# A change to a kernel

A Trainium2 kernel in raw Bass. Each change is traced through the code before it is run; then its result is given, and at the end why.

## The kernel

This version passes the check below. Parts that the changes do not touch are left out, as marked.

~~~python
from contextlib import ExitStack
import numpy as np
import concourse.bass as bass
from concourse import mybir
F32 = mybir.dt.float32
BF16 = mybir.dt.bfloat16
F32R = mybir.dt.float32r
I32 = mybir.dt.int32
ALU = mybir.AluOpType
ACT = mybir.ActivationFunctionType
AX_X = mybir.AxisListType.X
P = 128
B, T, D = 2, 1024, 256
KB = D // P
NT = T // P
HALF = 512
NC = T // HALF
TPC = HALF // P
TWO = NT // 2
# ... lines 20 to 24 left out
NG = HEADS // GH
RANK = 8
LR = 4 * RANK * D
LCH = 1024
NLCH = LR // LCH
GCOL = 32
QTOK = T // (P // GCOL)
LG = LCH // (P // GCOL)
# ... lines 33 to 53 left out
NCB = 28
NCOND = NCB * P
LEVELS = T.bit_length() - 1
GROUPS = (("shift_a", "gamma"), ("shift_ff", "scale_c", "f1_scale", "f2_scale"))
PU, PM, P1, P2, P3 = range(0, 10, 2)
NPAR = 10
VC = dict(norm1=0, norm2=2, ln3_g=4, ln3_b=6, q_b=8, k_b=10, q3_b=12, k3_b=14, D=16, b1=18, mb1=26,
          lam_re=34, lam_im=35, log_step=36)
NVC = 37
BV, BP, MB2, BV3, BP3, B20 = range(6)
GA, GF, S3, B3 = range(4)
# ... lines 65 to 67 left out
def mlps(layer, turn, between, after):
    order, ups = [(turn, 0)], 0
    for d in range(B * NTILE):
        more = list(between.get(d, []))
        while ups < min(B * NTILE, d + 1 + LAG + max(0, 2 - d % NF if d else 0)):
            order += more[:1] + [(f"u{layer}", ups)]
            more = more[1:]
            if ups == NTILE - 1:
                order.append((turn, 1))
            ups += 1
        order += more + [(f"d{layer}", d)] + after.get(d, [])
    return order
# ... lines 80 to 89 stand in the diff
          ("att", 1), ("ws", 2), ("az", 1)]
SECOND = mlps(1, "n2", {0: [None, ("pr", 1), ("pn", 1)]},
# ... lines 92 to 95 left out
SCHED = [x for x in SCHED if x]
# ... lines 97 to 121 left out
SCHED += [(part, TWO + j) for j in range(TWO // NC, TWO) for part in ("p3a", "p3")] + [("st", NC + 1), ("end", 1), ("eh", NC + 1)]
def turned(b, stage):
# ... lines 124 to 130 stand in the diff
    return [("o", NT - 3), ("t", NT - 1)] if stage == "az" else [("o", NT - 2), ("o", NT - 1)]
def y0_tiles(stage):
    return range(TWO // NC) if stage == "ya" else range(TWO // NC, TWO)
def act_jobs(stage, b):
    if stage in ("n0", "m", "n1", "n2", "x2", "n3"):
        return turned(b, stage)
    if stage in ("ma", "mb"):
# ... lines 138 to 143 stand in the diff
    if stage in ("wt", "wv"):
# ... lines 145 to 147 left out
    if stage in ("att", "az", "ao"):
        jobs = []
# ... lines 150 to 162 left out
    if stage in ("a1", "a2"):
        return [(b, stage)]
    if stage == "f2":
        return [(b, "f2", j) for j in range(TWO)]
    return []
# ... lines 168 to 175 stand in the diff
    if stage == "p3a":
        return [(b // TWO, "p3", b % TWO)]
    if stage in ("hd", "hx"):
        return [(b, stage)]
    if stage in ("d0", "d1"):
# ... lines 181 to 183 left out
    return [(b, "y0", j) for j in y0_tiles(stage)] if stage in ("ya", "y0") else []
# ... lines 185 to 191 left out
def number(jobs_of):
    jobs = [j for stage, b in SCHED for j in jobs_of(stage, b)]
    return {j: n for n, j in enumerate(jobs)}
def order(*stages):
    return {x: n for n, x in enumerate(x for x in SCHED if x[0] in stages)}
# ... lines 197 to 203 stand in the diff
def build(nc, I, out):
    AJ, DJ, SJ, MJ = number(act_jobs), number(dve_jobs), number(split_jobs), number(max_jobs)
# ... lines 206 to 211 stand in the diff
            return ctx.enter_context(nc.sbuf_tensor(name, shape, dt))
        def sem(name):
            return ctx.enter_context(nc.semaphore(name))
        with ExitStack() as halves:
            def half(name, n):
                return halves.enter_context(nc.sbuf_tensor(name, [P, n], F32R))
# ... lines 218 to 221 left out
        with ExitStack() as rounded:
            def at(name, start, shape):
                n = int(np.prod(shape[1:]))
                with ExitStack() as room:
                    if start:
                        room.enter_context(nc.sbuf_tensor(f"BEFORE_{name}", [P, start], F32))
                    return room.enter_context(nc.sbuf_tensor(name, shape, F32R))
# ... lines 229 to 240 left out
        R = sb("R", [P, 20736])
        X = sb("X", [P, B, NT, D])
        XN = sb("XN", [P, B, NT, D])
# ... lines 244 to 248 left out
        BA = sb("BA", [P, 2, KB, P])
# ... lines 250 to 252 left out
        BC = sb("BC", [P, 6, D])
        GB = sb("GB", [P, B, 4, D])
        BG = sb("BG", [P, B, D])
        VEC = sb("VEC", [P, NVC])
        PAR = sb("PAR", [P, B, NPAR * KB])
        LA = sb("LA", [P, B, 2, KB, RANK])
        LB = sb("LB", [P, B, 2, D])
        ident = sb("ident", [P, P])
# ... lines 261 to 263 left out
        RST = sb("RST", [P, B, NT])
# ... lines 265 to 267 left out
        SM = sb("SM", [P, B, NT])
        RSM = sb("RSM", [P, B, NT])
        RVEC = sb("RVEC", [P, 1])
        SG = sb("SG", [P, 2])
        TM = sb("TM", [P, 28])
        TI = sb("TI", [P, 1], I32)
        CTX = sb("CTX", [P, KB, GCOL])
        ADC = sb("ADC", [P, KB, B])
        ADS = sb("ADS", [P, 10])
        COLB = sb("COLB", [P, NCB, B])
        NB = sb("NB", [P, B, NT])
# ... lines 279 to 289 left out
        WQF = WQ3[:, :, :, :].rearrange("p a k d -> p (a k d)")
# ... lines 291 to 297 left out
        ROWS = R[0:B, 8192:8192 + NCOND]
# ... lines 299 to 303 left out
        CTXB = WAF[:, 6 * D:6 * D + B * KB * P].rearrange("p (b k m) -> p b k m", b=B, k=KB)
# ... lines 305 to 311 stand in the diff
        WRAP = ANG[:, 2, 0, :]
        TRIG = ANG[:, 3]
        ZB = [[R[:, 8192 + (3 * b + i) * T:8192 + (3 * b + i + 1) * T] for i in range(3)] for b in range(B)]
        W2L = R[:, 16640:16640 + 4096].rearrange("p (s k n) -> p s k n", s=2, k=KB)
        LRO = WQF[:, 512:512 + 2 * LG].rearrange("p (s n) -> p s n", s=2)
# ... lines 317 to 338 left out
        PA = ctx.enter_context(nc.psum_tensor("PA", [P, 4, HALF], F32))
        PD = ctx.enter_context(nc.psum_tensor("PD", [P, 4, HALF], F32))
# ... lines 341 to 349 left out
        s_win = [sem("cond_weights_in0"), sem("cond_weights_in1"), sem("cond_weights_in2")]
        s_l1in = sem("adapter_first_weights_in")
        s_bin = sem("broadcast_rows_in")
# ... lines 353 to 361 left out
        s_ctxb = sem("cond_columns_repeated")
        s_rowf = sem("cond_rows_full")
        s_rowe = sem("cond_rows_copied")
        s_cbf = sem("bias_columns_full")
# ... lines 366 to 375 stand in the diff
        s_ada = sem("ada_rows_ready")
# ... lines 377 to 380 left out
        s_bx = sem("state_maps_ready")
        s_par = sem("params_ready")
# ... lines 383 to 388 left out
        s_lrst = [sem("adapter_rows_spread0"), sem("adapter_rows_spread1")]
        s_vp = sem("v_padding_ready")
        s_afull = sem("act_bank_full")
        s_aev = sem("act_bank_evacuated")
        s_aevd = sem("act_bank_evacuated_by_dve")
        s_dfull = sem("dve_bank_full")
        s_dev = sem("dve_bank_evacuated")
        s_dstep = sem("dve_step")
        s_gstep = sem("pool_step")
        s_stats = sem("stats_ready")
        s_rstd = sem("rstd_ready")
        s_xn = sem("xn_ready")
# ... lines 401 to 441 left out
        def evacuated(e, *job):
            by_dve, n = AE[AJ[job]]
            e.wait_ge((s_aev, s_aevd)[by_dve], n)
# ... lines 445 to 464 left out
        def run(engine_stages):
            for stage, b in SCHED:
                if stage in engine_stages:
                    engine_stages[stage](b)
        block = ctx.enter_context(nc.Block())
        @block.sync
        def _(sp):
# ... lines 472 to 494 left out
            sp.dma_start(CT[:, :, :], I["ct"]).then_inc(s_bin, 16)
            sp.dma_start(BC[:, :, :], I["bc"].partition_broadcast(P)).then_inc(s_bin, 16)
# ... lines 497 to 502 left out
            sp.dma_start(LN3.rearrange("p (s d) -> p s d", s=2), I["lnrow"][3:5].partition_broadcast(P)).then_inc(s_gin, 16)
# ... lines 504 to 510 stand in the diff
                    sp.dma_start(W12[:, 0].rearrange("p (k n) -> p k n", k=KB), kp(I["w1_0"])).then_inc(s_w1in[0], 16)
# ... lines 512 to 518 stand in the diff
                        if which < 2:
# ... lines 520 to 525 left out
                        sp.dma_start(dst, src).then_inc(s_lrst[i % 2], 16)
# ... lines 527 to 598 left out
        def _(po):
# ... lines 600 to 610 left out
            i.then_inc(s_ctxb, 1)
            cnt = [0]
            def link(i):
# ... lines 614 to 619 stand in the diff
                    t = slice(h * TPC, (h + 1) * TPC)
# ... lines 621 to 627 left out
                    po.tensor_tensor(RST[:, b, t], ve_, MHALF[:, t], ALU.pow).then_inc(s_rstd, 1)
# ... lines 629 to 633 left out
            def prebias_in_mlp(layer, row):
                def f(part):
                    b, i = divmod(part, NTILE)
                    c, f_ = divmod(i, NF)
                    if 2 <= f_ < 2 + TPC:
# ... lines 639 to 647 stand in the diff
                    link(po.tensor_tensor(RST[:, b, t], VE[:, b, t], MHALF[:, t], ALU.pow))
                    po.tensor_tensor(NB[:, b, t], NB[:, b, t], RST[:, b, t], ALU.mult).then_inc(s_rstd, 1)
            def ada_rstd(_):
                po.wait_ge(s_ada_st, 1)
# ... lines 652 to 660 stand in the diff
                    link(po.tensor_tensor(CTXB[:, b].rearrange("p k m -> p (k m)"), GB[:, b, S3, :], LN3[:, D:2 * D], ALU.mult))
                    po.tensor_tensor(GB[:, b, S3, :], GB[:, b, S3, :], LN3[:, 0:D], ALU.mult)
                    link(po.tensor_tensor(GB[:, b, B3, :], GB[:, b, B3, :], CTXB[:, b].rearrange("p k m -> p (k m)"), ALU.add))
                po.sem_inc(s_last, 1)
            def normed(stage, eps, rms=False):
                return lambda b: rstd(stage, b, eps, rms)
# ... lines 667 to 671 left out
            def bu(part):
# ... lines 673 to 712 left out
            def step(n):
# ... lines 714 to 725 stand in the diff
        @block.scalar
        def _(act):
            act.wait_ge(s_ang, 1)
            act.activation(TRIG, ARG, ACT.Sin).then_inc(s_trig, 1)
            def hidden_rows(i):
# ... lines 731 to 762 stand in the diff
                while AE[seen[0]][0]:
                    seen[0] += 1
                assert n == seen[0], (job, n, seen)
                seen[0] += 1
                act.wait_ge(s_afull, n + 1)
                return PA[:, n % 4, :]
            def full_bank(*job):
# ... lines 770 to 775 stand in the diff
                n = SJ[job]
# ... lines 777 to 779 left out
            def high_weights(n):
                layer, w = divmod(n, 2)
                if layer == 0:
                    act.wait_ge(s_dfull, DJ[(w, "y0", TWO - 1)] + 1)
# ... lines 784 to 786 left out
                act.activation(WH[layer][w], W12[:, w], ACT.Copy).then_inc(s_whigh, 1)
            def modulated_tile(stage, p, layer):
                def f(b):
                    if stage == "ma":
                        act.wait_ge(s_par, 2)
                    for job in act_jobs(stage, b):
                        q = p * KB + job[3]
                        dst = tile_to_split(layer, job)
                        act.activation(dst, bank(*job), ACT.Identity,
                                       bias=PAR[:, b, q + KB:q + KB + 1], scale=PAR[:, b, q:q + 1]).then_inc(s_aev, 1)
# ... lines 797 to 802 stand in the diff
                            act.activation(XT[:, b, k, h * HALF:(h + 1) * HALF], bank(b, stage, h, k), ACT.Identity,
                                           bias=PAR[:, b, q + KB:q + KB + 1], scale=PAR[:, b, q:q + 1]).then_inc(s_aev, 1)
                return f
            def copied(stage, dst, func=ACT.Copy):
                def f(b):
                    for h in range(NC):
                        for k in range(KB):
                            act.activation(dst(b)[:, k, h * HALF:(h + 1) * HALF], bank(b, stage, h, k), func).then_inc(s_aev, 1)
                return f
            def hidden(stage, func, bias, layer):
                def f(part):
                    for b, tag, c, f_ in act_jobs(stage, part):
                        dst = tile_to_split(layer, (b, tag, c, f_))
                        act.activation(dst, bank(b, tag, c, f_), func, bias=vec(bias, f_)).then_inc(s_aev, 1)
# ... lines 817 to 832 left out
                def f(b):
                    for kind, t in attention(stage):
                        if kind == "s":
                            probs(b, t)
                        elif kind == "t":
                            probs_turned(b, t)
# ... lines 839 to 846 left out
                def f(b):
                    act.activation(Y8[:, s, :], bank(b, tag)[:, 0:QTOK], ACT.Copy).then_inc(s_aev, 1)
# ... lines 849 to 853 left out
            def copy_heads_out(m):
# ... lines 855 to 857 left out
                act.activation(UOS[m % 2], PA[:, 3, :], ACT.Copy).then_inc(s_uo, 1)
            def step(n):
                m, kt = divmod(n, NT)
                if n == 0:
                    act.wait_ge(s_afull, AJ[(1, "f2", TWO - 1)] + 1)
                if n >= 2:
                    act.wait_ge(s_pv, n - 1)
                for j in range(GH):
# ... lines 866 to 868 left out
                    act.wait_ge(s_efull, e + 1)
# ... lines 870 to 876 stand in the diff
                 "qk": qk, "att": att("att"), "az": att("az"), "x2": copied("x2", lambda b: X2T[b]), "a1": rank_rows("a1", 0), "a2": rank_rows("a2", 1),
# ... lines 878 to 880 left out
        def _(pe):
            def row_columns(o, row):
# ... lines 883 to 900 stand in the diff
                return m
# ... lines 902 to 932 stand in the diff
                    row_columns(abank(0, "ad", 0), TR[1]).then_inc(s_afull, 1)
                elif i == 1:
# ... lines 935 to 939 left out
                    m.then_inc(s_afull, 1)
                else:
                    pe.wait_ge(s_gelu, 1)
# ... lines 943 to 949 stand in the diff
                seen[0] += 1
                if hold[kind]:
                    hold[kind]()
                    hold[kind] = None
                if n >= 4:
                    if kind == "a":
                        evacuated(pe, *AORDER[n - 4])
                    else:
                        pe.wait_ge(ev, n - 3)
                return ps[0:rows_, n % 4, :]
            def abank(*job, rows_=P):
                return bank("a", AJ, sa, PA, None, job, rows_)
            def dbank(*job, rows_=P):
                return bank("d", DJ, sd, PD, s_dev, job, rows_)
            def turn(stage, src, norm=None):
                def f(b):
                    for job in act_jobs(stage, b):
# ... lines 967 to 975 stand in the diff
                        for t in range(TPC):
                            m = pe.transpose(o[:, t * P:(t + 1) * P], src(b)[:, h * TPC + t, k * P:(k + 1) * P], ident[:, :])
                        m.then_inc(s_afull, 1)
# ... lines 979 to 984 left out
            def xt_ready(b, stage, h):
                evacuated(pe, b, stage, h, KB - 1)
# ... lines 987 to 1000 stand in the diff
            def y0(stage):
# ... lines 1002 to 1018 left out
                def f(part):
                    pe.wait_ge(s_wh, 2 * layer + 1)
                    for b, tag, c, f_ in act_jobs(stage, part):
                        pe.wait_ge(s_split, SJ[(b, src, c, KB - 1)] + 1)
                        o = abank(b, tag, c, f_)
                        terms = [(k, w, x) for k in range(KB) for w, x in TERMS]
                        for n, (k, w, x) in enumerate(terms):
                            m = pe.matmul(o, parts[w][:, k, f_ * P:(f_ + 1) * P], XS[:, c, x, k, :],
                                          start=(n == 0), stop=(n == len(terms) - 1))
                        m.then_inc(s_afull, 1)
# ... lines 1029 to 1123 left out
                def f(b):
                    if stage == "att" and b == 0:
                        pe.wait_ge(s_dev, sd[0])
                    for kind, x in attention(stage):
                        {"s": scores, "v": values, "t": probs_turn, "o": times_v1}[kind](b, x)
                    if stage == "az":
                        hold["d"] = lambda: pe.wait_ge(s_exp1, (b + 1) * NT)
                return f
            def down(tag, src, s, ready):
                def f(b):
                    if tag == "a1":
                        pe.wait_ge(s_lowrank, 1)
                    ready(b)
                    o = abank(b, tag)
                    for k in range(KB):
                        for j in range(P // GCOL):
                            m = pe.matmul(o[GCOL * j:GCOL * j + RANK, 0:QTOK], LA[:, b, s, k, :],
                                          src(b)[:, k, j * QTOK:(j + 1) * QTOK], start=(k == 0), stop=(k == KB - 1))
                    m.then_inc(s_afull, 1)
# ... lines 1143 to 1280 left out
            def p3_first(part):
                b, j = divmod(part, TWO)
                c = j // (TWO // NC)
                if b:
                    heads_out_stored(pe, (B * NG - 2) * NC + c)
                    pe.wait_ge(s_dev, DJ[(NUNIT - NC + c, "hx")] + 1)
# ... lines 1287 to 1290 left out
            def p3(part):
# ... lines 1292 to 1297 stand in the diff
                 "n2": turn("n2", lambda b: XN[:, b], "pr"), "u1": up("u1", 1, "n2"), "d1": mlp_down("w21", "h1", 1),
# ... lines 1299 to 1304 left out
        def _(ve):
            cnt = [0]
            def link(i):
                cnt[0] += 1
                i.then_inc(s_dstep, 1)
                ve.wait_ge(s_dstep, cnt[0])
# ... lines 1311 to 1317 left out
            def tm(n):
                return TM[:, n:n + 1]
            ROUND = 1.5 * 2.0 ** 23
            DT, LR_, TH, RR, A0, A1, A2 = 0, 1, 2, 3, 10, 11, 12
            def exp(o, x):
# ... lines 1323 to 1333 left out
                l0(ve.tensor_tensor(tm(o), tm(A2), TI[:, :].bitcast(F32), ALU.mult))
# ... lines 1335 to 1341 stand in the diff
            l0(ve.tensor_copy(ARG[:, 1, 0:1], tm(TH)))
# ... lines 1343 to 1355 left out
            def stats(b, ready, halves=range(NC)):
                for h in halves:
# ... lines 1358 to 1363 left out
                    i.then_inc(s_stats, 1)
            def normalise(stage, b, mean):
                for h in range(NC):
                    ve.wait_ge(s_rstd, NORM[(stage, b)] * NC + h + 1)
                    for t in range(h * TPC, (h + 1) * TPC):
                        if mean:
                            i = ve.tensor_scalar(XN[:, b, t, :], X[:, b, t, :], MV[:, b, t, 0:1], RST[:, b, t:t + 1],
                                                 ALU.subtract, ALU.mult)
# ... lines 1372 to 1385 stand in the diff
                return VEC[:, VC[name]:VC[name] + KB].unsqueeze(2).to_broadcast([P, KB, B])
# ... lines 1387 to 1403 stand in the diff
            l0(ve.tensor_tensor(tm(A3), tm(NR), lam_im, ALU.mult))
# ... lines 1405 to 1415 left out
            ve.tensor_scalar(BX[:, 2, :], BX[:, 1, :], tm(WW), None, ALU.mult)
# ... lines 1417 to 1423 stand in the diff
                cos, sin = TRIG[:, 0, i:i + 1], TRIG[:, 1, i:i + 1]
                ve.tensor_scalar(T1[:, a], S2[:, a], sin, None, ALU.mult)
                link(ve.tensor_scalar(T2[:, a], C2[:, a], sin, None, ALU.mult))
                ve.scalar_tensor_tensor(C2[:, q], C2[:, a], cos, T1[:, a], ALU.mult, ALU.subtract)
# ... lines 1428 to 1433 stand in the diff
                ve.tensor_tensor(gb, c("gamma"), v("ln3_b"), ALU.mult)
# ... lines 1435 to 1438 left out
                l0(ve.tensor_tensor(p(P3), c("gamma"), v("ln3_g"), ALU.mult))
# ... lines 1440 to 1442 left out
                ve.tensor_tensor(p(PM + 1), sc, c("shift_ff"), ALU.add).then_inc(s_par, 1)
            def gated_maps(b):
# ... lines 1445 to 1463 stand in the diff
                ve.bn_aggr(ADS[0:B, 6:8], ADS[0:B, 0:6]).then_inc(s_ada_st, 1)
            def ada_normalise(_):
# ... lines 1466 to 1469 left out
            def hidden_rows(i):
                if i == 0:
                    ve.tensor_copy(ADC[:, :, :].rearrange("p k b -> p (k b)"), bank_of(0, "ad", 0)[:, 0:KB * B]).then_inc(s_aevd, 1)
                elif i == 1:
                    ve.tensor_tensor(TR[2], bank_of(0, "ad", 1)[0:B, 0:D], LNR[2], ALU.add).then_inc(s_aevd, 1)
# ... lines 1475 to 1478 left out
                    ve.tensor_copy(HIDC[:, :, 0:B], bank_of(0, "ad", 2)[:, 0:KB * B].rearrange("p (k b) -> p k b", b=B)
                                   ).then_inc(s_aevd, 1)
            sd = [0]
            def bank(*job, rows_=P):
                n = DJ[job]
                assert n == sd[0], (job, n, sd)
                sd[0] += 1
                ve.wait_ge(s_dfull, n + 1)
                return PD[0:rows_, n % 4, :]
# ... lines 1488 to 1493 left out
            def add_bank(b, tag, j, pre=None):
                if pre:
                    ve.wait_ge(s_pre, PRE[pre] * NC + j // 2 + 1)
                x = X[:, b, two(j), :]
# ... lines 1498 to 1507 stand in the diff
                ve.wait_ge(s_lbin, 32)
# ... lines 1509 to 1512 left out
            def bu(part):
# ... lines 1514 to 1518 left out
                ve.tensor_tensor(T1, bank(b, "bu", c, 0), C2[:, q], ALU.mult).then_inc(s_dev, 1)
                ve.tensor_tensor(T2, bank(b, "bu", c, 1), S2[:, q], ALU.mult).then_inc(s_dev, 1)
# ... lines 1521 to 1527 left out
                def f(b):
                    for j in y0_tiles(stage):
                        add_bank(b, "y0", j)
                    ve.wait_ge(s_dev, sd[0])
                    stats(b, lambda h: None, [int(stage == "y0")])
# ... lines 1533 to 1573 left out
            def bank_of(*job):
                n = AJ[job]
                ve.wait_ge(s_afull, n + 1)
                return PA[:, n % 4, :]
            def wt(b):
                ve.tensor_copy(WVT.rearrange("p k n -> p (k n)"), bank_of(b, "wt", 0)).then_inc(s_aevd, 1)
                ve.wait_ge(s_zs, B * NC)
                ve.tensor_copy(VBC.rearrange("p k m -> p (k m)"), bank_of(b, "wt", 1)[:, 0:KB * P]).then_inc(s_aevd, 1)
            def wv(b):
                ve.tensor_copy(WA[:, 2].rearrange("p k d -> p (k d)"), bank_of(b, "wv", 0)).then_inc(s_aevd, 1)
                row = BC[:, BP, :]
                ve.wait_ge(s_bin, 32)
                ve.tensor_tensor(row, bank_of(b, "wv", 1)[:, 0:D], row, ALU.add).then_inc(s_aevd, 1)
# ... lines 1587 to 1620 left out
                def f(b):
                    for kind, x in attention(stage):
                        {"s": scores_max, "v": values, "t": probs_low, "o": weighted_values}[kind](b, x)
# ... lines 1624 to 1706 left out
            def end_half(part):
                b, h = divmod(part, NC)
                tiles = range(h * TPC, (h + 1) * TPC)
                ve.wait_ge(s_stats, NORM[("end", b)] * NC + h + 1)
# ... lines 1711 to 1716 left out
                ve.wait_ge(s_rstd, NORM[("end", b)] * NC + h + 1)
                for t in tiles:
# ... lines 1719 to 1726 stand in the diff
                 "f2": f2, "fn": lambda b: normalise("f2", b, True), "qk3": qk3, "v3": v3, "mx": reduce_max,
# ... lines 1728 to 1779 left out
~~~

## The check

Each version is built for the chip and then run in the instruction-level simulator with its race detector on. The run must end, and the outputs must be finite and agree with the reference within bounds. A version can fail by a data race, a semaphore race, a deadlock, NaN or inf, wrong values, a read of memory that it has not written, or a refusal by the build. The simulator fills memory that was never written with NaN and refuses most reads of bytes that still belong to an earlier tile. The race detector takes semaphore waits and drains, with what follows from them, as order. Queue order serves between TensorE's matmuls and transposes, except in the row-tile case below; on another engine it does not order a compute instruction's write after an earlier compute instruction's read, whatever the distance. It also counts as data races, when nothing orders them, two engines on one PSUM bank and 32-partition quadrant, reads included; two matmuls from different row tiles of one tiling mode into one bank and quadrant; and two Pool instructions in which different Q7 cores both read or both write the same 16 partitions, the cores being counted from each operand's start partition. A wait on an engine's compute instruction covers its earlier compute instructions. Most reads of SBUF or PSUM bytes last written under another tensor's name are refused, padding included.

## Change 1, to the kernel above

~~~diff
--- before.py
+++ after.py
@@ -80,10 +80,12 @@
 def weave(*lists):
     return [x for n in range(max(map(len, lists))) for one in lists for x in one[n:n + 1]]
 assert NLCH == 8 and TWO == P // GCOL
-SCHED = [("nn", 0), ("n0", 0), ("bu", 0), ("cg", 0), ("sx", 1), ("nn", 1), ("bu", 1), ("as", 0), ("ya", 0), ("n0", 1), ("an", 0),
-         ("bu", 2), ("ad", 0), ("y0", 0), ("cg", 1), ("ad", 1), ("bu", 3), ("ws", 0), ("ad", 2), ("gb", 0), ("lr", 0), ("yn", 0),
-         ("lr", 1), ("ya", 1), ("ma", 0), ("lr", 2), ("y0", 1), ("mb", 0), ("lr", 3), ("lr", 4)]
-FIRST = mlps(0, "m", {0: [None, ("ws", 1), ("lr", 5), ("lr", 6), ("lr", 7), ("yn", 1)]},
+SCHED = [("gg", 0), ("nn", 0), ("n0", 0), ("ba", 0), ("cg", 0), ("bu", 0), ("as", 0), ("sx", 1), ("nn", 1), ("an", 0), ("bu", 1),
+         ("ad", 0), ("gr", 0), ("gg", 1), ("ya", 0), ("ad", 1), ("n0", 1), ("gc", 0), ("bu", 2), ("ad", 2), ("y0", 0), ("cg", 1),
+         ("lr", 0), ("bu", 3), ("ws", 0), ("bg", 0), ("yn", 0), ("yn", 1), ("lr", 1), ("ma", 0), ("ya", 1), ("lr", 2), ("y0", 1),
+         ("mb", 0)]
+FIRST = mlps(0, "m", {0: [None, ("ws", 1), ("yn", 2)], 1: [("yn", 3)], 2: [("gk", 0)], 4: [("gk", 1)], 5: [("lr", 3)],
+                      6: [("gb", 0)], 8: [("lr", 4)], 11: [("lr", 5)], 13: [("lr", 6)], 16: [("lr", 7)]},
              {NTILE - 1: [("h0", 0)], B * NTILE - 6: [("wt", 0)], B * NTILE - 4: [("wv", 0)]})
 SCHED += FIRST[1:] + [("h0", 1)]
 SCHED += [("n1", 0), ("qk", 0), ("lb", 0), ("att", 0), ("az", 0), ("n1", 1), ("ao", 0), ("qk", 1), ("pr", 0), ("pn", 0),
@@ -124,7 +126,7 @@
     return [(b, stage, h, k) for h in range(NC) for k in range(KB)]
 def attention(stage):
     if stage == "att":
-        jobs = [("s", 0), ("s", 1)] + [("v", j) for j in range(TWO)]
+        jobs = [("v", 0), ("s", 0), ("s", 1)] + [("v", j) for j in range(1, TWO)]
         for t in range(NT - 1):
             jobs += [("t", t)] + [("s", t + 2)] * (t + 2 < NT) + [("o", t - 2)] * (t >= 2)
         return jobs
@@ -138,6 +140,8 @@
         return turned(b, "m")[:KB] if stage == "ma" else turned(b, "m")[KB:]
     if stage == "ad":
         return [(0, "ad", b)]
+    if stage in ("gg", "ba", "gr", "gc", "gk", "lr"):
+        return [(b, stage)]
     if stage in ("u0", "u1"):
         b, i = divmod(b, NTILE)
         return [(b, "h" + stage[1], i // NF, i % NF)]
@@ -168,8 +172,6 @@
 def split_jobs(stage, b):
     return act_jobs(stage, b) if stage in ("m", "ma", "mb", "n2", "u0", "u1") else []
 def dve_jobs(stage, b):
-    if stage == "lr":
-        return [(b, "lr")]
     if stage == "bu":
         b, c = divmod(b, NC)
         return [(b, "bu", c, s) for s in range(2)]
@@ -197,7 +199,7 @@
 def evacuations(jobs):
     seen, out = [0, 0], []
     for _, tag, *_ in jobs:
-        by_dve = int(tag in ("ad", "wt", "wv", "q", "k", "v1", "p", "o", "qk3", "v3", "f2"))
+        by_dve = int(tag in ("ad", "gc", "wt", "wv", "q", "k", "v1", "p", "o", "qk3", "v3", "f2"))
         seen[by_dve] += 1
         out.append((by_dve, seen[by_dve]))
     return out
@@ -206,6 +208,10 @@
     AE = evacuations(AJ)
     NORM = order("n0", "y0", "h0", "pr", "f2", "end")
     PRE = order("y0", "h0", "pr", "f2")
+    NORMED = order("h0", "pr", "f2")
+    halves_done = [("nn", b, h) for tag, b in SCHED if tag == "nn" for h in range(NC)]
+    halves_done += [("yn", *divmod(part, NC)) for tag, part in SCHED if tag == "yn"]
+    FIRSTN_HALF = {x: n + 1 for n, x in enumerate(halves_done)}
     ctx = ExitStack()
     with ctx:
         def sb(name, shape, dt=F32):
@@ -305,7 +311,7 @@
         BX = R[:, 14592:14592 + 4 * D].rearrange("p (s d) -> p s d", s=4)
         T1 = R[:, 15616:15616 + HALF]
         T2 = R[:, 16128:16128 + HALF]
-        GR = [T1, T2]
+        GR = [T1, R[:, 7680:7680 + HALF]]
         ANG = R[:, 7168:7168 + 4 * 2 * LEVELS].rearrange("p (a s n) -> p a s n", a=4, s=2)
         TURNS = ANG[:, 0, 0, :]
         ARG = ANG[:, 1]
@@ -366,10 +372,9 @@
         s_cbe = sem("bias_columns_copied")
         s_colf = sem("cond_columns_full")
         s_cole = sem("cond_columns_copied")
-        s_gbf = sem("gate_banks_full")
-        s_gbe = sem("gate_banks_copied")
-        s_baf = sem("state_map_bank_full")
-        s_bae = sem("state_map_copied")
+        s_rowin = sem("decay_exponents_ready")
+        s_decay = sem("decays_ready")
+        s_gates = sem("gate_rows_ready")
         s_xn0 = sem("first_xn_ready")
         s_ada_st = sem("ada_stats")
         s_ada_rs = sem("ada_rstd")
@@ -504,7 +509,7 @@
             for n in range(NLCH + 2):
                 if n < NLCH:
                     if n >= 2:
-                        sp.wait_ge(s_dfull, DJ[(n - 2, "lr")] + 1)
+                        sp.wait_ge(s_afull, AJ[(n - 2, "lr")] + 1)
                     cols = slice(n * LCH, (n + 1) * LCH)
                     sp.dma_start(W2L[:, n % 2], kp(I["l2_w2"])[:, :, cols]).then_inc(s_l2in[n % 2], 16)
                 if n == 1:
@@ -512,7 +517,7 @@
                     sp.dma_start(W12[:, 1].rearrange("p (f d) -> p f d", f=NF), kp(I["w2_0"])).then_inc(s_w2in[0], 16)
                 if n >= 2:
                     i = n - 2
-                    sp.wait_ge(s_dev, DJ[(i, "lr")] + 1)
+                    evacuated(sp, i, "lr")
                     which, part = divmod(i * LCH, RANK * D)
                     for b in range(B):
                         src = LRO[b:P:GCOL, i % 2, :]
@@ -614,6 +619,22 @@
                 cnt[0] += 1
                 i.then_inc(s_gstep, 1)
                 po.wait_ge(s_gstep, cnt[0])
+            def tm(n):
+                return TM[:, n:n + 1]
+            E0, E1, E2, ROUND = 8, 9, 13, 1.5 * 2.0 ** 23
+            po.wait_ge(s_rowin, 1)
+            link(po.tensor_scalar(tm(E0), tm(1), -87.0, 88.0, ALU.max, ALU.min))
+            link(po.tensor_scalar(tm(E1), tm(E0), 1.4426950408889634, ROUND, ALU.mult, ALU.add))
+            link(po.tensor_scalar(tm(E1), tm(E1), -ROUND, None, ALU.add))
+            link(po.tensor_scalar(tm(E0), tm(E1), -0.693359375, tm(E0), ALU.mult, ALU.add))
+            link(po.tensor_scalar(tm(E0), tm(E1), 2.12194440e-4, tm(E0), ALU.mult, ALU.add))
+            link(po.tensor_scalar(tm(E2), tm(E0), 1 / 5040, 1 / 720, ALU.mult, ALU.add))
+            for q in (1 / 120, 1 / 24, 1 / 6, 0.5, 1.0, 1.0):
+                link(po.tensor_scalar(tm(E2), tm(E2), tm(E0), q, ALU.mult, ALU.add))
+            link(po.tensor_scalar(tm(E1), tm(E1), 127.0, 2.0 ** 23, ALU.add, ALU.mult))
+            link(po.tensor_copy(TI[:, :], tm(E1)))
+            link(po.tensor_tensor(RVEC[:, :], tm(E2), TI[:, :].bitcast(F32), ALU.mult))
+            po.sem_inc(s_decay, 1)
             def rstd(stage, b, eps, rms=False):
                 for h in range(NC):
                     po.wait_ge(s_stats, NORM[(stage, b)] * NC + h + 1)
@@ -639,9 +660,9 @@
                         po.wait_ge(s_split, SJ[(b, f"h{layer}", c, f_)] + 1)
                         prebias(b, c * TPC + f_ - 2, row(b))
                 return f
-            def first_rstd(b):
+            def first_rstd(stage, b):
                 for h in range(NC):
-                    po.wait_ge(s_stats, NORM[("n0", b)] * NC + h + 1)
+                    po.wait_ge(s_stats, NORM[(stage, b)] * NC + h + 1)
                     t = slice(h * TPC, (h + 1) * TPC)
                     po.tensor_scalar(NB[:, b, t], MV[:, b, t, 0], -1.0, None, ALU.mult)
                     link(po.tensor_scalar(VE[:, b, t], MV[:, b, t, 1], 1e-5, None, ALU.add))
@@ -652,9 +673,15 @@
                 po.tensor_scalar(ADS[0:B, 8:9], ADS[0:B, 7:8], 1e-5, None, ALU.add).then_inc(s_ada_rs, 1)
                 po.wait_ge(s_ada_rs, 1)
                 po.tensor_tensor(ADS[0:B, 9:10], ADS[0:B, 8:9], MHALF[0:B, 0:1], ALU.pow).then_inc(s_ada_rs, 1)
+            def gated_bias(_):
+                po.wait_ge(s_gates, B)
+                po.wait_ge(s_bin, 32)
+                for b in range(B):
+                    i = po.tensor_tensor(BG[:, b, :], BC[:, B20, :], GB[:, b, GF, :], ALU.mult)
+                link(i)
             def last_norm_rows(_):
                 po.wait_ge(s_gin, 64)
-                po.wait_ge(s_gbe, 2 * B)
+                evacuated(po, 1, "gk")
                 for b in range(B):
                     both = GB[:, b, 2:4, :].rearrange("p s d -> p (s d)")
                     link(po.tensor_tensor(both, both, BROW[:, 2 * D:4 * D], ALU.add))
@@ -714,12 +741,12 @@
                 m, kt = divmod(n, NT)
                 if n == 0:
                     for b in range(B):
-                        po.wait_ge(s_xn, (PRE[("f2", b)] + 1) * NC)
+                        po.wait_ge(s_xn, (NORMED[("f2", b)] + 1) * NC)
                         for t in range(NT):
                             prebias(b, t, BC[:, BP3, :])
                 if kt == 0 and 1 <= m < NUNIT - 1:
                     heads_out(m - 1)
-            run({"nn": first_rstd, "as": ada_rstd, "gb": last_norm_rows, "bu": bu, "y0": normed("y0", 1e-5),
+            run({"nn": lambda b: first_rstd("n0", b), "bg": gated_bias, "as": ada_rstd, "gb": last_norm_rows, "bu": bu, "y0": lambda b: first_rstd("y0", b),
                  "d0": prebias_in_mlp(0, lambda b: BG[:, b, :]), "h0": normed("h0", 1e-6, rms=True), "att": att,
                  "pr": normed("pr", 1e-6, rms=True), "d1": prebias_in_mlp(1, lambda b: BC[:, MB2, :]), "x2": x2,
                  "f2": normed("f2", 1e-5), "qk3": qk3, "step": step, "end": normed("end", 1e-5)})
@@ -731,32 +758,8 @@
                 if i == 1:
                     act.wait_ge(s_hid, 1)
                     act.activation(TR[3], TR[2], ACT.Gelu).then_inc(s_gelu, 1)
-            def cond_rows(g_):
-                n = GCOL * len(GROUPS[g_])
-                act.wait_ge(s_rowf, g_ + 1)
-                act.activation(GR[g_][0:n], PD[0:n, g_, :], ACT.Copy).then_inc(s_rowe, 1)
             act.wait_ge(s_cbf, 1)
-            act.activation(COLB[:, :, :].rearrange("p n b -> p (n b)"), PA[:, 3, 0:NCB * B], ACT.Copy).then_inc(s_cbe, 1)
-            cond_rows(0)
-            def gate_bank(i):
-                act.wait_ge(s_gbf, i + 1)
-                u, b = divmod(i, B)
-                act.activation(GB[:, b, 2 * u:2 * u + 2, :].rearrange("p s d -> p (s d)"), PD[:, (2 + b, b)[u], :], ACT.Copy
-                               ).then_inc(s_gbe, 1)
-            def first_normalise(b):
-                for h in range(NC):
-                    act.wait_ge(s_rstd, NORM[("n0", b)] * NC + h + 1)
-                    for t in range(h * TPC, (h + 1) * TPC):
-                        i = act.activation(XN[:, b, t, :], X[:, b, t, :], ACT.Identity, bias=NB[:, b, t:t + 1],
-                                           scale=RST[:, b, t:t + 1])
-                    i.then_inc(s_xn0, 1)
-                if b == 0:
-                    cond_rows(1)
-                    for n in range(2 * B):
-                        gate_bank(n)
-                    act.wait_ge(s_baf, 1)
-                    act.activation(BA[:, :, :, :].rearrange("p s k n -> p (s k n)"), PA[:, 2, :], ACT.Copy).then_inc(s_bae, 1)
-                    act.wait_ge(s_par, 1)
+            act.activation(COLB[:, :, :].rearrange("p n b -> p (n b)"), PD[:, 2, 0:NCB * B], ACT.Copy).then_inc(s_cbe, 1)
             seen = [0]
             def bank(*job):
                 n = AJ[job]
@@ -770,6 +773,35 @@
                 n = AJ[job]
                 act.wait_ge(s_afull, n + 1)
                 return PA[:, n % 4, :]
+            def half_normalised(b, h):
+                for t in range(h * TPC, (h + 1) * TPC):
+                    i = act.activation(XN[:, b, t, :], X[:, b, t, :], ACT.Identity, bias=NB[:, b, t:t + 1],
+                                       scale=RST[:, b, t:t + 1])
+                i.then_inc(s_xn0, 1)
+            def first_normalise(b):
+                for h in range(NC):
+                    act.wait_ge(s_rstd, NORM[("n0", b)] * NC + h + 1)
+                    half_normalised(b, h)
+                    if b == 0 and h == 0:
+                        n = GCOL * len(GROUPS[0])
+                        act.wait_ge(s_rowf, 1)
+                        act.activation(GR[0][0:n], PD[0:n, 0, :], ACT.Copy).then_inc(s_rowe, 1)
+            def second_normalise(part):
+                b, h = divmod(part, NC)
+                act.wait_ge(s_rstd, NORM[("y0", b)] * NC + h + 1)
+                half_normalised(b, h)
+            def gate_rows(tag, u):
+                def f(b):
+                    act.activation(GB[:, b, u:u + 2, :].rearrange("p s d -> p (s d)"), bank(b, tag), ACT.Copy).then_inc(s_aev, 1)
+                return f
+            def grouped_rows(b):
+                act.activation(GR[1], bank(b, "gr"), ACT.Copy).then_inc(s_aev, 1)
+            def state_maps(b):
+                act.activation(BA[:, :, :, :].rearrange("p s k n -> p (s k n)"), bank(b, "ba"), ACT.Copy).then_inc(s_aev, 1)
+            def lr(n):
+                if n >= 2:
+                    act.wait_ge(s_lrst[n % 2], 16 * B * (n // 2))
+                act.activation(LRO[:, n % 2, :], bank(n, "lr")[:, 0:LG], ACT.Copy).then_inc(s_aev, 1)
             def vec(name, k=0):
                 return VEC[:, VC[name] + k:VC[name] + k + 1]
             def tile_to_split(layer, job):
@@ -797,6 +829,8 @@
                 return f
             def modulated(stage, p):
                 def f(b):
+                    if stage == "n0" and b == 0:
+                        act.wait_ge(s_par, 1)
                     for h in range(NC):
                         for k in range(KB):
                             q = p * KB + k
@@ -870,7 +904,8 @@
                     act.activation(PB[:, n % 2, j, :], PA[:, e % NEB, :], ACT.Exp).then_inc(s_exp3, 1)
                 if n == NSTEP - 1:
                     copy_heads_out(NUNIT - 1)
-            run({"ws": high_weights, "nn": first_normalise, "ad": hidden_rows, "n0": modulated("n0", PU),
+            run({"ws": high_weights, "nn": first_normalise, "yn": second_normalise, "gg": gate_rows("gg", 0),
+                 "gk": gate_rows("gk", 2), "gr": grouped_rows, "ba": state_maps, "lr": lr, "ad": hidden_rows, "n0": modulated("n0", PU),
                  "ma": modulated_tile("ma", PM, 0), "mb": modulated_tile("mb", PM, 0), "m": modulated_tile("m", PM, 0), "n1": modulated("n1", P1),
                  "n2": modulated_tile("n2", P2, 1), "n3": modulated("n3", P3),
                  "u0": hidden("u0", ACT.Gelu_apprx_tanh, "b1", 0), "u1": hidden("u1", ACT.Gelu, "mb1", 1),
@@ -883,18 +918,17 @@
                 for k in range(KB):
                     m = pe.transpose(o[:, k * B:(k + 1) * B], row[:, k * P:(k + 1) * P], ident[0:B, 0:B])
                 return m
-            def cond_rows(g_):
+            def cond_rows(o, g_):
                 for k in range(KB):
                     for j, name in enumerate(GROUPS[g_]):
-                        m = pe.matmul(PD[GCOL * j:GCOL * (j + 1), g_, :], CTX[:, k, :],
+                        m = pe.matmul(o[GCOL * j:GCOL * (j + 1), :], CTX[:, k, :],
                                       WC[:, k, CW[name] * P:CW[name] * P + HALF], start=(k == 0), stop=(k == KB - 1))
-                m.then_inc(s_rowf, 1)
-            def cond_columns(g_):
-                pe.wait_ge(s_rowe, g_ + 1)
+                return m
+            def cond_columns(o, g_):
                 n = GCOL * len(GROUPS[g_])
                 for i in range(HALF // P):
-                    m = pe.transpose(PA[:, g_, i * n:(i + 1) * n], GR[g_][0:n, i * P:(i + 1) * P], ident[0:n, 0:n])
-                m.then_inc(s_colf, 1)
+                    m = pe.transpose(o[:, i * n:(i + 1) * n], GR[g_][0:n, i * P:(i + 1) * P], ident[0:n, 0:n])
+                return m
             def repeated_row(o, b, name, n):
                 for k in range(KB):
                     m = pe.matmul(o, CTXB[:, b, k, :], WC[:, k, CW[name] * P:CW[name] * P + n], start=(k == 0), stop=(k == KB - 1))
@@ -902,31 +936,38 @@
             pe.wait_ge(s_const, 3)
             pe.wait_ge(s_rin, 16)
             for n in range(NCB):
-                m = pe.transpose(PA[:, 3, n * B:(n + 1) * B], ROWS[:, n * P:(n + 1) * P], ident[0:B, 0:B])
+                m = pe.transpose(PD[:, 2, n * B:(n + 1) * B], ROWS[:, n * P:(n + 1) * P], ident[0:B, 0:B])
             m.then_inc(s_cbf, 1)
             pe.wait_ge(s_tin, 16)
             pe.wait_ge(s_win[0], 32)
-            cond_rows(0)
-            cond_columns(0)
-            pe.wait_ge(s_win[1], 16)
-            pe.wait_ge(s_win[2], 16)
-            cond_rows(1)
-            pe.wait_ge(s_ctxb, 1)
-            for b in range(B):
-                repeated_row(PD[:, 2 + b, 0:D], b, "gate_a", D)
-                repeated_row(PD[:, 2 + b, D:2 * D], b, "gate_ff", D).then_inc(s_gbf, 1)
-            cond_columns(1)
-            for b in range(B):
-                repeated_row(PD[:, b, :], b, "gamma", HALF).then_inc(s_gbf, 1)
-            pe.wait_ge(s_bx, 1)
-            for s in range(2):
-                for k in range(KB):
-                    m = pe.transpose(PA[:, 2, (2 * s + k) * P:(2 * s + k + 1) * P], BX[:, 2 + s, k * P:(k + 1) * P], ident[:, :])
-            m.then_inc(s_baf, 1)
-            def a_banks_free():
-                pe.wait_ge(s_cole, 2)
-                pe.wait_ge(s_bae, 1)
+            cond_rows(PD[:, 0, :], 0).then_inc(s_rowf, 1)
+            pe.wait_ge(s_rowe, 1)
+            cond_columns(PD[:, 3, :], 0).then_inc(s_colf, 1)
+            def d_banks_free():
+                pe.wait_ge(s_cole, 1)
                 pe.wait_ge(s_cbe, 1)
+            def gates(b):
+                if b == 0:
+                    pe.wait_ge(s_ctxb, 1)
+                    pe.wait_ge(s_win[1], 16)
+                o = abank(b, "gg")
+                repeated_row(o[:, 0:D], b, "gate_a", D)
+                repeated_row(o[:, D:2 * D], b, "gate_ff", D).then_inc(s_afull, 1)
+            def last_rows(b):
+                repeated_row(abank(b, "gk"), b, "gamma", HALF).then_inc(s_afull, 1)
+            def state_maps(b):
+                pe.wait_ge(s_bx, 1)
+                o = abank(b, "ba")
+                for s in range(2):
+                    for k in range(KB):
+                        m = pe.transpose(o[:, (2 * s + k) * P:(2 * s + k + 1) * P], BX[:, 2 + s, k * P:(k + 1) * P], ident[:, :])
+                m.then_inc(s_afull, 1)
+            def grouped_rows(b):
+                pe.wait_ge(s_win[2], 16)
+                cond_rows(abank(b, "gr"), 1).then_inc(s_afull, 1)
+            def grouped_columns(b):
+                evacuated(pe, b, "gr")
+                cond_columns(abank(b, "gc"), 1).then_inc(s_afull, 1)
             def hidden_rows(i):
                 if i == 0:
                     pe.wait_ge(s_ada, 1)
@@ -943,7 +984,7 @@
                     row_columns(abank(0, "ad", 2), TR[3]).then_inc(s_afull, 1)
             sa, sd = [0], [0]
             AORDER = list(AJ)
-            hold = {"a": a_banks_free, "d": lambda: pe.wait_ge(s_gbe, 2 * B)}
+            hold = {"a": None, "d": d_banks_free}
             def bank(kind, jobs, seen, ps, ev, job, rows_):
                 n = jobs[job]
                 assert n == seen[0], (job, n, seen)
@@ -967,9 +1008,11 @@
                         h, k = job[2:]
                         if k == 0:
                             if norm == "n0":
-                                pe.wait_ge(s_xn0, b * NC + h + 1)
+                                pe.wait_ge(s_xn0, FIRSTN_HALF[("nn", b, h)])
+                            elif norm == "y0":
+                                pe.wait_ge(s_xn0, FIRSTN_HALF[("yn", b, h)])
                             elif norm:
-                                pe.wait_ge(s_xn, PRE[(norm, b)] * NC + h + 1)
+                                pe.wait_ge(s_xn, NORMED[(norm, b)] * NC + h + 1)
                             elif stage == "x2":
                                 pe.wait_ge(s_dev, DJ[(b, "w21", (h + 1) * TPC - 1)] + 1)
                         o = abank(*job)
@@ -987,14 +1030,16 @@
             def lr(n):
                 evacuated(pe, 0, "ad", 2)
                 pe.wait_ge(s_l2in[n % 2], 16 * (n // 2 + 1))
-                o = dbank(n, "lr")
+                o = abank(n, "lr")
                 for k in range(KB):
                     for j in range(P // GCOL):
                         m = pe.matmul(o[GCOL * j:GCOL * (j + 1), 0:LG], HIDC[:, k, :],
                                       W2L[:, n % 2, k, j * LG:(j + 1) * LG], start=(k == 0), stop=(k == KB - 1))
-                m.then_inc(s_dfull, 1)
+                m.then_inc(s_afull, 1)
             def bu(part):
                 b, c = divmod(part, NC)
+                if part == 0:
+                    evacuated(pe, 0, "ba")
                 xt_ready(b, "n0", c)
                 for s in range(2):
                     project(dbank(b, "bu", c, s), BA[:, s], 0, b, c, s_dfull)
@@ -1292,6 +1337,7 @@
                 b, j = divmod(part, TWO)
                 p3_half(held[-1], b, j, 1).then_inc(s_dfull, 1)
             run({"n0": turn("n0", lambda b: XN[:, b], "n0"), "ad": hidden_rows, "lr": lr, "bu": bu, "ya": y0("ya"), "y0": y0("y0"),
+                 "gg": gates, "gk": last_rows, "ba": state_maps, "gr": grouped_rows, "gc": grouped_columns,
                  "ma": turn("ma", lambda b: XN[:, b], "y0"), "mb": turn("mb", lambda b: XN[:, b], "y0"),
                  "m": turn("m", lambda b: XN[:, b], "y0"), "u0": up("u0", 0, "m"), "d0": mlp_down("w20", "h0", 0),
                  "n1": turn("n1", lambda b: XN[:, b], "h0"), "wt": wt, "wv": wv, "qk": qk, "att": att("att"), "az": att("az"), "ao": att("ao"),
@@ -1335,7 +1381,7 @@
             lam_re, lam_im = (VEC[:, VC[n]:VC[n] + 1] for n in ("lam_re", "lam_im"))
             l0(ve.tensor_copy(tm(LR_), VEC[:, VC["log_step"]:VC["log_step"] + 1]))
             exp(DT, LR_)
-            ve.tensor_tensor(tm(LR_), lam_re, tm(DT), ALU.mult)
+            ve.tensor_tensor(tm(LR_), lam_re, tm(DT), ALU.mult).then_inc(s_rowin, 1)
             l0(ve.tensor_tensor(tm(TH), lam_im, tm(DT), ALU.mult))
             PI1, PI2, PI3 = 6.28125, 1.93500518798828125e-3, 3.0199159819e-7
             angle = ARG[:, 1, :]
@@ -1372,14 +1418,12 @@
                         else:
                             i = ve.tensor_scalar(XN[:, b, t, :], X[:, b, t, :], RST[:, b, t:t + 1], None, ALU.mult)
                     i.then_inc(s_xn, 1)
-            def cond_columns(g_):
-                ve.wait_ge(s_colf, g_ + 1)
-                turned_ = PA[:, g_, 0:HALF // P * GCOL * len(GROUPS[g_])].rearrange("p (i j c) -> p j i c", i=HALF // P, c=GCOL)
+            def cond_columns(o, g_):
+                turned_ = o[:, 0:HALF // P * GCOL * len(GROUPS[g_])].rearrange("p (i j c) -> p j i c", i=HALF // P, c=GCOL)
                 for j, name in enumerate(GROUPS[g_]):
                     q = slice(CW[name], CW[name] + HALF // P)
                     i = ve.tensor_tensor(COLR[:, q, :], turned_[:, j, :, 0:B], COLB[:, q, :], ALU.add)
-                i.then_inc(s_cole, 1)
-                ve.wait_ge(s_cole, g_ + 1)
+                return i
             def c(name):
                 return COLR[:, CW[name]:CW[name] + KB, :]
             def v(name):
@@ -1387,17 +1431,12 @@
             def p(n):
                 return PAR[:, :, n * KB:(n + 1) * KB].rearrange("p b k -> p k b")
             stats(0, lambda h: ve.wait_ge(s_xin[0][h], 16))
-            ve.wait_ge(s_cbe, 1)
-            cond_columns(0)
-            ve.tensor_scalar(p(PU), c("scale_a"), 1.0, None, ALU.add)
-            ve.tensor_copy(p(PU + 1), c("shift_a")).then_inc(s_par, 1)
-            exp(RR, LR_)
-            ve.tensor_copy(RVEC[:, :], tm(RR))
+            ve.wait_ge(s_decay, 1)
             ve.wait_ge(s_trig, 1)
             cos, sin = TRIG[:, 0, 0:1], TRIG[:, 1, 0:1]
             NR, NI, DEN, FR, FI, UU, WW, A3, A4 = 14, 15, 16, 17, 18, 4, 5, 6, 7
-            ve.tensor_scalar(tm(NR), cos, tm(RR), -1.0, ALU.mult, ALU.add)
-            ve.tensor_tensor(tm(NI), sin, tm(RR), ALU.mult)
+            ve.tensor_scalar(tm(NR), cos, RVEC[:, 0:1], -1.0, ALU.mult, ALU.add)
+            ve.tensor_tensor(tm(NI), sin, RVEC[:, 0:1], ALU.mult)
             l0(ve.tensor_tensor(tm(A4), lam_im, lam_im, ALU.mult))
             ve.scalar_tensor_tensor(tm(DEN), lam_re, lam_re, tm(A4), ALU.mult, ALU.add)
             ve.tensor_tensor(tm(A0), tm(NI), lam_im, ALU.mult)
@@ -1417,7 +1456,6 @@
             l0(ve.tensor_scalar(BX[:, 3, :], BX[:, 0, :], tm(WW), None, ALU.mult))
             ve.scalar_tensor_tensor(BX[:, 2, :], BX[:, 0, :], tm(UU), BX[:, 2, :], ALU.mult, ALU.add)
             ve.scalar_tensor_tensor(BX[:, 3, :], BX[:, 1, :], tm(UU), BX[:, 3, :], ALU.mult, ALU.subtract).then_inc(s_bx, 1)
-            cond_columns(1)
             def table_level(i):
                 n = 1 << i
                 a, q = slice(0, n), slice(n, 2 * n)
@@ -1428,6 +1466,17 @@
                 link(ve.scalar_tensor_tensor(S2[:, q], S2[:, a], cos, T2[:, a], ALU.mult, ALU.add))
             for i in range(LEVELS - 1):
                 table_level(i)
+                if i == 2:
+                    ve.wait_ge(s_cbe, 1)
+                    ve.wait_ge(s_colf, 1)
+                    link(cond_columns(PD[:, 3, :], 0))
+                    ve.sem_inc(s_cole, 1)
+                    ve.tensor_scalar(p(PU), c("scale_a"), 1.0, None, ALU.add)
+                    ve.tensor_copy(p(PU + 1), c("shift_a")).then_inc(s_par, 1)
+            def grouped_columns(b):
+                cond_columns(bank_of(b, "gc"), 1).then_inc(s_aevd, 1)
+                evacuated(ve, b, "gc")
+                params()
             def params():
                 sf, sc, gb = (TM[:, 16 + 4 * n:20 + 4 * n].rearrange("p (k b) -> p k b", k=KB) for n in range(3))
                 ve.tensor_scalar(sf, c("scale_ff"), 1.0, None, ALU.add)
@@ -1445,19 +1494,16 @@
                 if b == 0:
                     ve.wait_ge(s_bin, 32)
                     ve.wait_ge(s_gin, 64)
-                ve.wait_ge(s_gbe, B)
+                evacuated(ve, b, "gg")
                 gates = GB[:, b, 0:2, :].rearrange("p s d -> p (s d)")
                 link(ve.tensor_tensor(gates, gates, BROW[:, 0:2 * D], ALU.add))
+                ve.sem_inc(s_gates, 1)
                 for s in range(2):
                     ve.scalar_tensor_tensor(CG[:, b, s, :], CT[:, s, :], SG[:, s:s + 1], GB[:, b, GA, :], ALU.mult, ALU.mult)
                 for k in range(KB):
                     i = ve.scalar_tensor_tensor(DG[:, b, k, :], ident[:, :], VEC[:, VC["D"] + k:VC["D"] + k + 1],
                                                 GB[:, b, GA, k * P:(k + 1) * P], ALU.mult, ALU.mult)
                 i.then_inc(s_cg, 1)
-                if b:
-                    for a in range(B):
-                        ve.tensor_tensor(BG[:, a, :], BC[:, B20, :], GB[:, a, GF, :], ALU.mult)
-                    params()
             def ada_stats(_):
                 ve.wait_ge(s_ain, 48)
                 l0(ve.bn_stats(ADS[0:B, 0:6], TR[0]))
@@ -1498,10 +1544,6 @@
                 ve.tensor_tensor(x, pair(bank(b, tag, j)), x, ALU.add).then_inc(s_dev, 1)
             def first_stats(b):
                 stats(b, lambda h: ve.wait_ge(s_xin[b][h], 16))
-            def lr(n):
-                if n >= 2:
-                    ve.wait_ge(s_lrst[n % 2], 16 * B * (n // 2))
-                ve.tensor_copy(LRO[:, n % 2, :], bank(n, "lr")[:, 0:LG]).then_inc(s_dev, 1)
             def lb(_):
                 for u in range(2):
                     ve.wait_ge(s_lrst[u], 16 * B * NLCH // 2)
@@ -1719,8 +1761,8 @@
                     i = ve.scalar_tensor_tensor(XN[:, b, t, :], XN[:, b, t, :], RST[:, b, t:t + 1], X[:, b, t, :],
                                                 ALU.mult, ALU.add)
                 i.then_inc(s_fin, 1)
-            run({"ws": low_weights, "yn": lambda b: normalise("y0", b, True), "pn": lambda b: normalise("pr", b, False),
-                  "sx": first_stats, "cg": gated_maps, "as": ada_stats, "an": ada_normalise, "ad": hidden_rows, "lr": lr, "bu": bu,
+            run({"ws": low_weights, "pn": lambda b: normalise("pr", b, False),
+                  "sx": first_stats, "cg": gated_maps, "as": ada_stats, "an": ada_normalise, "ad": hidden_rows, "gc": grouped_columns, "bu": bu,
                  "ya": y0("ya"), "y0": y0("y0"), "ma": split("ma"), "mb": split("mb"), "m": split("m"), "n2": split("n2"), "u0": split("u0"),
                  "u1": split("u1"), "d0": d0, "h0": h0, "lb": lb, "wt": wt, "wv": wv, "qk": qk, "att": att("att"), "az": att("az"),
                  "ao": att("ao"), "pr": pr, "d1": d1,
~~~

### Trace

1. The hunks in diff order.
 - SCHED and FIRST: new stages "gg", "ba", "gr", "gc", "gk" and "bg"; "lr" and "yn" are moved, and "yn" now counts halves.
 - `attention("att")`: ("v", 0) comes first.
 - `act_jobs`: six single-job stages on PA. `dve_jobs`: "lr" is dropped. `evacuations`: "gc" goes to DVE.
 - `build`: NORMED and FIRSTN_HALF. GR[1] moves to R[7680:8192].
 - Semaphores: the gate-bank and state-map pairs go; s_rowin, s_decay and s_gates arrive.
 - SP: "lr" waits go through s_afull and `evacuated`.
 - Pool: an exponential in TM 8, 9, 13, TI and RVEC; `first_rstd` also serves "y0"; `gated_bias`; new waits.
 - ACT: the prologue loses `cond_rows(0)`. COLB comes from PD bank 2. Second normalisation, gate rows, grouped rows, state maps and lr are added.
 - PE: the prologue uses PD banks 2, 0 and 3; the other condition work becomes run stages on PA.
 - DVE: the decay arrives from Pool, group 0 columns are taken at table level 2, and `params` runs in "gc". `lr` and "yn" are removed.

2. SCHED numbering. `number` walks SCHED in order. Its first entry is ("gg", 0), and `act_jobs` gives [(0, "gg")] for it, so AJ[(0, "gg")] = 0, bank 0. "gg" is not in the DVE tuple, so AE[0] = (0, 1): ACT evacuates it. Next come the four "n0" jobs as 1 to 4 ("nn" has no bank job), "ba" as 5, and the "ad" 0 job. Lines 92 to 95 and 97 to 121 are partly left out; the printed continuations only append or filter None, so the head of SCHED stands as printed.

3. Pool exponential. Does TI or LR_ race with DVE? DVE's `exp(DT, LR_)` ends with an `l0` on the TI read, and only afterwards does the tensor_tensor into tm(LR_) carry `.then_inc(s_rowin, 1)`. Pool reads tm(1) after `po.wait_ge(s_rowin, 1)`. The Pool columns 8, 9 and 13 miss DVE's 0 to 7, 10 to 12 and 14 to 18. `params` uses columns 16 to 27, also distinct. RVEC is written under `link`, then `po.sem_inc(s_decay, 1)` fires, and DVE waits on s_decay before reading RVEC. The operands are SBUF only, so Pool's lack of PSUM access does not matter. What lines 1343 to 1355 do with TI is left out.

4. GR[1] space. ANG spans 7168 to 7168 + 4·2·10 = 7248, since LEVELS = 10. GR[1] spans 7680 to 8192, and ROWS starts at 8192. No overlap among the printed names here.

5. PE prologue, in issue order:
 - 28 transposes into PD bank 2, `m.then_inc(s_cbf, 1)`.
 - `pe.wait_ge(s_tin, 16)` and `pe.wait_ge(s_win[0], 32)`, both from input DMAs.
 - `cond_rows(PD[:, 0, :], 0).then_inc(s_rowf, 1)`, so s_rowf = 1.
 - `pe.wait_ge(s_rowe, 1)`.
 - `cond_columns(PD[:, 3, :], 0).then_inc(s_colf, 1)`.
 After that only function definitions and the hold table follow, then `run`. The first PE stage is "gg": `gates(0)`, whose last matmul carries `.then_inc(s_afull, 1)`.
 Question: who raises s_rowe, and can it happen before PE enters `run`?

6. ACT, in issue order:
 - `act.wait_ge(s_ang, 1)`, the Sin, s_trig.
 - `act.wait_ge(s_cbf, 1)`, COLB from PD bank 2, s_cbe = 1.
 - The old `cond_rows(0)` call is deleted, and with it the s_rowe increment in the prologue.
 - `run`, first stage ("gg", 0): `gate_rows("gg", 0)(0)` calls `bank(0, "gg")`. Here n = 0, AE[0][0] = 0, seen = 0, and the code issues `act.wait_ge(s_afull, n + 1)`, that is s_afull ≥ 1.
 - Second stage ("nn", 0): `first_normalise(0)`, whose h = 0 trip waits s_rowf and issues `act.activation(GR[0][0:n], PD[0:n, 0, :], ACT.Copy).then_inc(s_rowe, 1)`.
 This is the only printed increment of s_rowe, and it stands behind the "gg" wait on the same in-order ACT stream.

7. Putting 5 and 6 together. PE stops at s_rowe ≥ 1 with s_rowe = 0. ACT stops at s_afull ≥ 1 with s_afull = 0. Raising s_afull needs `gates(0)`, behind PE's wait. Raising s_rowe needs "nn" 0, behind ACT's wait. Could anything else raise s_afull? The printed increments are all in PE stage functions reached from `run`, and "gg" 0 is the first of those. `gates` itself is only defined in the prologue, never called there. Could ACT skip "gg"? Its run table holds `"gg": gate_rows("gg", 0)`, so no. The cycle has two engines and two semaphores, and no timing loosens it.

8. Spread of the stall. DVE can do stats(0), the decay part (Pool and s_trig are both reachable) and BX. At table level i = 2 it waits `ve.wait_ge(s_colf, 1)`, which PE never raises. Pool can complete the `first_rstd` work for "n0" batch 0, then later waits on DVE or ACT results. SP is held at lr chunk 2 by `sp.wait_ge(s_afull, AJ[(0, "lr")] + 1)`, or earlier. No engine reaches an end.

9. Does anything fail before the stall? The accesses made up to then:
 - PD bank 2 is read by ACT after s_cbf, while PE writes PD bank 0; these are different banks.
 - Bank 0 has no reader yet, since GR[0] is never copied.
 - Column tiles at partitions 0 to 63 of bank 0 come from the same rows of the array, with disjoint quadrants.
 - NB and VE for batch 0 are written by Pool after s_stats.
 None of these gives a race.

10. Remaining places, briefly. FIRSTN_HALF gives nn (0,0), (0,1), (1,0), (1,1) as 1 to 4 and yn parts 0 to 3 as 5 to 8, matching ACT's increment order. NORMED drops y0 from DVE's s_xn count, and DVE no longer runs "yn"; the "f2" entry for b = 1 is consistent. `params` now follows "gc", whose column read is ordered by `evacuated(ve, b, "gc")`. `gated_bias` waits s_gates = 2 and both gate rows are linked before `ve.sem_inc(s_gates, 1)`. LRO reuse on ACT waits s_lrst at 16·2·(n // 2) before overwriting, the same count as before.

11. Weighing. The printed lines show one fault, certain on every schedule: PE's prologue wait on s_rowe against ACT's first run stage waiting on s_afull. It comes near the kernel's start, before any later access could go wrong, and steps 3, 4, 9 and 10 yield nothing earlier. The forecast is that the kernel hangs, with PE on the row-copy semaphore and ACT on the bank-full semaphore.

Verdict before the run: it deadlocks (chance of passing: 3 in 100).

### Result

The version deadlocked.

~~~text
DeadlockException: Deadlock detected!
simulate(): machine quiescent with 37 timeline(s) still parked — deadlock:
  core 0 I-2801: parked on SemWait { wait: SyncWait { sync_type: semaphore, id: 127, ant_name: Some("cond_rows_copied"), wait_mode: sem_ge_imm, wait_value: Some(1), wait_reg: None }, receive_overhead_ns: 29 }
  core 0 I-385: parked on SemWait { wait: SyncWait { sync_type: semaphore, id: 169, ant_name: Some("states_ready"), wait_mode: sem_ge_imm, wait_value: Some(1), wait_reg: None }, receive_overhead_ns: 35 }
[cut]
~~~

## Trying a fix

Steps 5 to 7 found this: I-2801 parked on "cond_rows_copied" (id 127), value 1, is PE's s_rowe wait; the ACT line is cut. Swapping "nn" and "gg" suffices. Separately, GR[0] is T1, which table levels 0 to 2 overwrite before s_colf; that wait moves up.

~~~diff
--- before.py
+++ after.py
@@ -81,5 +81,5 @@
     return [x for n in range(max(map(len, lists))) for one in lists for x in one[n:n + 1]]
 assert NLCH == 8 and TWO == P // GCOL
-SCHED = [("gg", 0), ("nn", 0), ("n0", 0), ("ba", 0), ("cg", 0), ("bu", 0), ("as", 0), ("sx", 1), ("nn", 1), ("an", 0), ("bu", 1),
+SCHED = [("nn", 0), ("gg", 0), ("n0", 0), ("ba", 0), ("cg", 0), ("bu", 0), ("as", 0), ("sx", 1), ("nn", 1), ("an", 0), ("bu", 1),
          ("ad", 0), ("gr", 0), ("gg", 1), ("ya", 0), ("ad", 1), ("n0", 1), ("gc", 0), ("bu", 2), ("ad", 2), ("y0", 0), ("cg", 1),
          ("lr", 0), ("bu", 3), ("ws", 0), ("bg", 0), ("yn", 0), ("yn", 1), ("lr", 1), ("ma", 0), ("ya", 1), ("lr", 2), ("y0", 1),
@@ -1465,9 +1465,9 @@
                 ve.scalar_tensor_tensor(C2[:, q], C2[:, a], cos, T1[:, a], ALU.mult, ALU.subtract)
                 link(ve.scalar_tensor_tensor(S2[:, q], S2[:, a], cos, T2[:, a], ALU.mult, ALU.add))
+            ve.wait_ge(s_colf, 1)
             for i in range(LEVELS - 1):
                 table_level(i)
                 if i == 2:
                     ve.wait_ge(s_cbe, 1)
-                    ve.wait_ge(s_colf, 1)
                     link(cond_columns(PD[:, 3, :], 0))
                     ve.sem_inc(s_cole, 1)
~~~

ACT now reaches the GR[0] copy with only s_rstd and s_rowf needed, and both come without "gg"; bank numbers stay. DVE's stats precede its earlier s_colf wait, so no new cycle arises, and PE's reads of T1 finish before table scratch is written. The remaining risk is a conflict in left-out layouts, above all WC kept for the late "gk" or the new GR[1] space. Chance of passing: 72 in 100.

The patched version failed with a data race.

~~~text
RaceCondition: Single-core race (core 0)
WRITE(HSR) without proper synchronization with prior op READ(R) which is PE instruction #285, but this WRITE is only synchronized with PE instructions through #272.
Prior Instruction I-3158 :  PE Matmult wait:S[act_bank_evacuated]>=23 out=[dt.float32@PA_set+1024:[[2048, 128], [1, 512]]] in=[dt.float32@R_set+3072:[[20736, 128], [1, 512]], dt.float32@WA_set+1536:[[2048, 128], [1, 128]]] start_tensor_calc=True stop_tensor_calc=False tile_size=(128, 128) tile_position=(0, 0) 
Current Instruction I-8883 : DVE TensorCopy wait:S[act_bank_evacuated]>=26 out=[dt.float32r@HSR_set+3072:[[8192, 128], [1, 512]]] in=[dt.float32@R_set+15104:[[20736, 128], [1, 512]]]  update:S[dve_step]++1
~~~

### A second try, on top of the first

The first fault is gone: the run passes the opening wait, and a race it hid shows. I-3158 reads R+3072 and WA+1536, the "gamma" weights and CTXB[0], so it belongs to last_rows(0). I-8883 is DVE's TensorCopy into HSR+3072; by AE's count, act_bank_evacuated 26 is the seventh "u0" tile. FIRST puts ("gk", 0) behind that tile, so DVE may split it while PE still reads. HSR's placement is left out; it likely overlays R. The new late entries 2: [("gk", 0)] and 4: [("gk", 1)] set this off. Both reads must precede every hidden split. Behind ("gg", 1) they share its live WC and CTXB, and each split's bank wait covers them; a wait on DVE alone would not save overwritten weights.

~~~diff
--- before.py
+++ after.py
@@ -82,8 +82,8 @@
 assert NLCH == 8 and TWO == P // GCOL
 SCHED = [("nn", 0), ("gg", 0), ("n0", 0), ("ba", 0), ("cg", 0), ("bu", 0), ("as", 0), ("sx", 1), ("nn", 1), ("an", 0), ("bu", 1),
-         ("ad", 0), ("gr", 0), ("gg", 1), ("ya", 0), ("ad", 1), ("n0", 1), ("gc", 0), ("bu", 2), ("ad", 2), ("y0", 0), ("cg", 1),
+         ("ad", 0), ("gr", 0), ("gg", 1), ("gk", 0), ("gk", 1), ("ya", 0), ("ad", 1), ("n0", 1), ("gc", 0), ("bu", 2), ("ad", 2), ("y0", 0), ("cg", 1),
          ("lr", 0), ("bu", 3), ("ws", 0), ("bg", 0), ("yn", 0), ("yn", 1), ("lr", 1), ("ma", 0), ("ya", 1), ("lr", 2), ("y0", 1),
          ("mb", 0)]
-FIRST = mlps(0, "m", {0: [None, ("ws", 1), ("yn", 2)], 1: [("yn", 3)], 2: [("gk", 0)], 4: [("gk", 1)], 5: [("lr", 3)],
+FIRST = mlps(0, "m", {0: [None, ("ws", 1), ("yn", 2)], 1: [("yn", 3)], 5: [("lr", 3)],
                       6: [("gb", 0)], 8: [("lr", 4)], 11: [("lr", 5)], 13: [("lr", 6)], 16: [("lr", 7)]},
              {NTILE - 1: [("h0", 0)], B * NTILE - 6: [("wt", 0)], B * NTILE - 4: [("wv", 0)]})
~~~

Group 0 already needed the gamma columns, and gates(0) waited for CTXB, so both inputs are ready. Each split now follows both "gk" reads through ACT's bank count. The total of PA jobs stays, and the bank waits follow the new order without a cycle. The remaining risk is the late "lr" and "gb" stages: their rows and weights may meet a left-out overlay in the same way. Chance of passing: 62 in 100.

The patched version passed the check.

The pass confirms that the deadlock and the reported race are gone; the version was not run on a chip. No run tested the `s_colf` move alone. It cures the likely T1 race but puts levels 0 to 2 behind `s_colf`, which a separate GR[0] would not need if space allows. The late "gk" placement is given up. The race names one split, so "must precede every hidden split" is unproven. That HSR shares bytes with R is no guess: the message sets a write of HSR against a read of R. Only HSR's exact placement is in left-out lines. The second try's remark on a DVE wait is too wide. A wait that covered only the first "gk" would leave ("gk", 1) to read overwritten weights. One that covered both would save them, but whether it could be met rests on left-out lines.

## Why change 1 failed

The deciding rule for the deadlock is stream order: a wait holds back every later instruction of its engine's stream. Before the change, `cond_rows(0)` in ACT's prologue made the row copy ahead of all stages. A chip would hang too: the Trainium skill's page on debugging hangs lists unsatisfiable semaphore waits as a cause. No chip run is shown.

The second fault falls under another rule: storage may be reused only behind an order, here made by a wait, that covers its last reader. The gamma matmuls used to stand in PE's prologue, before `run`, so every stage of hidden tiles came later. The late "gk" stages lost that protection. The same rule governs T1, where `cond_columns(0)` once waited for `s_colf` before DVE reached any table level.

The trace in hindsight. The forecast of a deadlock was right, and step 7 decided it by joining the waits of steps 5 and 6. Step 4 left a gap: it checked only GR[1], while GR[0] stayed on T1. `table_level` writes its first n columns, n being 1, 2 and 4, with nothing printed to order that against ACT's copy and PE's read. The deadlock hid this likely race, and the first try mended it before any run could show it. Step 10 did not ask what the "gk" stages still read once hidden tiles are being split; the first try's run showed that race. Its forecast had named WC and the late "gk" as a risk. Step 3 rested on the unseen body of `l0`, and step 2 on partly omitted SCHED lines, though the head of the list is printed.

To carry over. When a copy moves from an engine's prologue into a scheduled stage while its consumer's wait stays in another engine's prologue, check that no earlier stage on the copying engine waits for work behind that prologue wait. When a reader moves later, check also who reuses the storage that it reads.
